# A change to a kernel

A Trainium2 kernel in Tile. Each change is traced through the code before it is run; then its result is given, and at the end why.

## The inputs

The reference program's inputs, by name, type and shape:

~~~text
x: float32 [128, 64, 128]
cond_1024: float32 [128, 128]
ctx_1024: float32 [128, 64, 128]
L0_xcond_adaln_w: float32 [128, 768]
L0_xcond_adaln_b: float32 [768]
L0_xcond_qkv_w: float32 [128, 384]
L0_xcond_qkv_b: float32 [384]
L0_xcond_sa_proj_w: float32 [128, 128]
L0_xcond_sa_proj_b: float32 [128]
L0_xcond_q_w: float32 [128, 128]
L0_xcond_q_b: float32 [128]
L0_xcond_kv_w: float32 [128, 256]
L0_xcond_kv_b: float32 [256]
L0_xcond_ca_proj_w: float32 [128, 128]
L0_xcond_ca_proj_b: float32 [128]
L0_xcond_fc1_w: float32 [128, 512]
L0_xcond_fc1_b: float32 [512]
L0_xcond_fc2_w: float32 [512, 128]
L0_xcond_fc2_b: float32 [128]
L1_xcond_Wq: float32 [128, 128]
L1_xcond_bq: float32 [128]
L1_xcond_Wkv: float32 [128, 256]
L1_xcond_bkv: float32 [256]
L1_xcond_Wp: float32 [128, 128]
L1_xcond_bp: float32 [128]
L1_xcond_Wss_q: float32 [128, 256]
L1_xcond_bss_q: float32 [256]
L1_xcond_Wss_kv: float32 [128, 256]
L1_xcond_bss_kv: float32 [256]
L2_xcond_W_mod: float32 [128, 768]
L2_xcond_b_mod: float32 [768]
L2_xcond_W_qkv: float32 [128, 384]
L2_xcond_b_qkv: float32 [384]
L2_xcond_W_proj: float32 [128, 128]
L2_xcond_b_proj: float32 [128]
L2_xcond_W_qc: float32 [128, 128]
L2_xcond_b_qc: float32 [128]
L2_xcond_W_kvc: float32 [128, 256]
L2_xcond_b_kvc: float32 [256]
L2_xcond_W_cproj: float32 [128, 128]
L2_xcond_b_cproj: float32 [128]
L2_xcond_W_mlp1: float32 [128, 512]
L2_xcond_b_mlp1: float32 [512]
L2_xcond_W_mlp2: float32 [512, 128]
L2_xcond_b_mlp2: float32 [128]
L3_xcond_ln_gamma: float32 [128]
L3_xcond_ln_beta: float32 [128]
L3_xcond_Wq: float32 [128, 128]
L3_xcond_Wk: float32 [128, 128]
L3_xcond_Wv: float32 [128, 128]
L3_xcond_router_W: float32 [384, 3]
L3_xcond_router_b: float32 [3]
L3_xcond_e_w1: float32 [3, 384, 256]
L3_xcond_e_b1: float32 [3, 256]
L3_xcond_e_w2: float32 [3, 256, 128]
L3_xcond_e_b2: float32 [3, 128]
L3_xcond_gate_w1: float32 [384, 128]
L3_xcond_gate_b1: float32 [128]
L3_xcond_gate_w2: float32 [128, 128]
L3_xcond_gate_b2: float32 [128]
L3_xcond_out_w: float32 [128, 128]
L3_xcond_out_b: float32 [128]
~~~

## The kernel

This version passes the check below.

~~~python
from contextlib import ExitStack
import concourse.bass as bass
import concourse.tile as tile
from concourse import mybir
from concourse.bass import ts
from concourse.masks import make_identity
from concourse._compat import with_exitstack
F32 = mybir.dt.float32
AF = mybir.ActivationFunctionType
ALU = mybir.AluOpType
AX = mybir.AxisListType
PSUM = bass.MemoryType.PSUM
P = 128
NST = 16
TT = 4
NB = 8
L = 64
NT = TT * P
HD = 8
_VECS = [
    ("L0_xcond_adaln_b", 6), ("L0_xcond_qkv_b", 3), ("L0_xcond_sa_proj_b", 1),
    ("L0_xcond_q_b", 1), ("L0_xcond_kv_b", 2), ("L0_xcond_fc1_b", 4), ("L0_xcond_fc2_b", 1),
    ("L1_xcond_bq", 1), ("L1_xcond_bkv", 2), ("L1_xcond_bss_q", 2), ("L1_xcond_bss_kv", 2),
    ("L2_xcond_b_mod", 6), ("L2_xcond_b_qkv", 3), ("L2_xcond_b_proj", 1),
    ("L2_xcond_b_qc", 1), ("L2_xcond_b_kvc", 2), ("L2_xcond_b_mlp1", 4), ("L2_xcond_b_mlp2", 1),
    ("L3_xcond_ln_gamma", 1), ("L3_xcond_ln_beta", 1), ("L3_xcond_e_b1", 6),
    ("L3_xcond_gate_b1", 1), ("L3_xcond_gate_b2", 1), ("L3_xcond_out_b", 1),
]
_NVEC = sum(n for _, n in _VECS)
_ROW = {}
for _name, _n in _VECS:
    _ROW[_name] = sum(n for _, n in _VECS[: len(_ROW)])
_WTS = {
    "L0_xcond_adaln_w": (1, 768), "L0_xcond_qkv_w": (1, 384), "L0_xcond_sa_proj_w": (1, 128),
    "L0_xcond_q_w": (1, 128), "L0_xcond_kv_w": (1, 256), "L0_xcond_ca_proj_w": (1, 128),
    "L0_xcond_fc1_w": (1, 512), "L0_xcond_fc2_w": (4, 128),
    "L1_xcond_Wss_q": (1, 256), "L1_xcond_Wss_kv": (1, 256), "L1_xcond_Wq": (1, 128),
    "L1_xcond_Wkv": (1, 256), "L1_xcond_Wp": (1, 128),
    "L2_xcond_W_mod": (1, 768), "L2_xcond_W_qkv": (1, 384), "L2_xcond_W_proj": (1, 128),
    "L2_xcond_W_qc": (1, 128), "L2_xcond_W_kvc": (1, 256), "L2_xcond_W_cproj": (1, 128),
    "L2_xcond_W_mlp1": (1, 512), "L2_xcond_W_mlp2": (4, 128),
    "L3_xcond_Wq": (1, 128), "L3_xcond_Wk": (1, 128), "L3_xcond_Wv": (1, 128),
    "L3_xcond_router_W": (3, 3), "L3_xcond_e_w1": (9, 256), "L3_xcond_e_w2": (6, 128),
    "L3_xcond_gate_w1": (3, 128), "L3_xcond_gate_w2": (1, 128), "L3_xcond_out_w": (1, 128),
}
_RAW = [
    "x", "cond_1024", "ctx_1024", *_WTS,
    "L0_xcond_ca_proj_b", "L1_xcond_bp", "L2_xcond_b_cproj", "L3_xcond_router_b", "L3_xcond_e_b2",
]
@with_exitstack
def tile_kernel(ctx: ExitStack, tc: tile.TileContext, a: dict, out: bass.AP):
    nc = tc.nc
    V, S, G, T = nc.vector, nc.scalar, nc.gpsimd, nc.tensor
    cp = ctx.enter_context(tc.tile_pool(name="cp", bufs=1))
    def const(shape, name):
        return cp.tile(shape, F32, tag=name, name=name)
    x_d = a["x"].rearrange("b n c -> (b n) c").rearrange("(s t p) c -> s p t c", t=TT, p=P)
    ctx_d = a["ctx_1024"].rearrange("b n c -> (b n) c").rearrange("(s t p) c -> s p t c", t=TT, p=P)
    out_d = out.rearrange("b n c -> (b n) c").rearrange("(s t p) c -> s p t c", t=TT, p=P)
    cond = const([P, P], "cond")
    nc.sync.dma_start(cond, a["cond_1024"])
    vec_rows = const([_NVEC, P], "vec_rows")
    nc.scalar.dma_start(vec_rows, a["vecs"])
    mask = const([P, 4], "mask")
    nc.scalar.dma_start(mask, a["mask"])
    w = {}
    def load_weights(prefix, pool=cp):
        for name, (k, n) in _WTS.items():
            if name.startswith(prefix):
                t = pool.tile([P, k, n], F32, tag=name, name=name)
                src = a[name]
                if len(src.shape) == 3:
                    src = src.rearrange("e c n -> (e c) n")
                nc.sync.dma_start(t, src.rearrange("(k p) n -> p k n", p=P))
                w[name] = t
    xs = [const([P, TT, P], f"x{s}") for s in range(NST)]
    def load_groups(which):
        for s in which:
            nc.sync.dma_start(xs[s], x_d[s])
    load_weights("L0_xcond_adaln")
    load_groups((0, 1))
    load_weights(("L0_xcond_qkv", "L0_xcond_sa"))
    load_groups((2, 3))
    load_weights(("L0_xcond_q_", "L0_xcond_kv", "L0_xcond_ca", "L0_xcond_f"))
    load_groups(range(4, NST))
    load_weights("L1")
    load_weights("L2")
    load_weights(("L3_xcond_W", "L3_xcond_r", "L3_xcond_g", "L3_xcond_o"))
    row_bias = {}
    for name, n in (("L0_xcond_ca_proj_b", P), ("L1_xcond_bp", P), ("L2_xcond_b_cproj", P), ("L3_xcond_router_b", 3)):
        t = const([P, n], name)
        nc.scalar.dma_start(t, a[name].rearrange("(o n) -> o n", o=1).broadcast_to([P, n]))
        row_bias[name] = t
    e_b2 = const([3, P], "e_b2")
    nc.scalar.dma_start(e_b2, a["L3_xcond_e_b2"])
    ident = const([P, P], "ident")
    make_identity(nc, ident)
    nhalf = const([P, TT], "nhalf")
    G.memset(nhalf, -0.5)
    stack = ExitStack()
    mp = stack.enter_context(tc.tile_pool(name="mp", bufs=1))
    dp = ctx.enter_context(tc.tile_pool(name="dp", bufs=1, space=bass.MemoryType.DRAM))
    pools = (
        stack.enter_context(tc.tile_pool(name="wk", bufs=2)),
        stack.enter_context(tc.tile_pool(name="mm", bufs=2, space=PSUM)),
        stack.enter_context(tc.tile_pool(name="sc", bufs=1, space=PSUM)),
        stack.enter_context(tc.tile_pool(name="pt", bufs=1, space=PSUM)),
    )
    def mm(name):
        return pools[1].tile([P, 512], F32, tag="mm", name=name)
    vbds = [mp.tile([P, NB, 8, 32], F32, tag=f"vbd{i}", name=f"vbd{i}") for i in range(2)]
    def clear(t):
        G.memset(t, 0.0)
        G.memset(t[0:L, :, :, 16:17], 1.0)
        G.memset(t[L:P, :, :, 17:18], 1.0)
    vec = const([P, _NVEC], "vec")
    vec1 = const([P, _NVEC], "vec1")
    condT = const([P, P], "condT")
    scT = const([P, P], "scT")
    mods = {}
    def col(name, i=0):
        r = _ROW[name] + i
        return vec[:, r : r + 1]
    proj_bias = {}
    def modulations(wname, bname, n, scales):
        mods[wname] = const([P, n, P], "mod_" + wname)
        def part(which):
            pm = mm("pm")
            for j, i in enumerate(which):
                T.matmul(pm[:, ts(j, P)], w[wname][:, 0, ts(i, P)], scT, start=True, stop=True)
            for j, i in enumerate(which):
                r = _ROW[bname] + i
                b = (vec1 if i in scales else vec)[:, r : r + 1]
                V.tensor_scalar_add(mods[wname][:, i, :], pm[:, ts(j, P)], b)
        return [lambda q=q: part(range(q, min(q + 2, n))) for q in range(0, n, 2)]
    def folded_column(wp, bp, bv, i):
        pb = mm("pb")
        T.matmul(pb[:, 0:1], w[wp][:, 0], col(bv, i), start=True, stop=True)
        t = const([P, 1], "pb_" + wp)
        V.tensor_add(t, pb[:, 0:1], col(bp))
        proj_bias[wp] = t
    gates = {}
    def gate_table(wmod, wp):
        table = dp.tile([2, P, P], F32, tag="gate_" + wp, name="gate_" + wp)
        rows = const([P, 2, P], "gate_rows")
        gb = const([P, P], "gate_bias")
        V.tensor_scalar_mul(gb, mods[wmod][:, 2, :], proj_bias[wp])
        pg = mm("pg")
        for i, src in enumerate((mods[wmod][:, 2, :], gb)):
            T.transpose(pg[:, ts(i, P)], src, ident)
        V.tensor_copy(rows, pg[:, 0 : 2 * P].rearrange("p (i c) -> p i c", i=2))
        nc.sync.dma_start(table.rearrange("i b c -> b i c"), rows)
        gates[wp] = table
    def folded_row(wp, bp, bv):
        bvs = const([P, P], "bvs")
        V.tensor_copy(bvs, col(bv, 1).broadcast_to([P, P]))
        pb = mm("pb")
        T.matmul(pb[:, :P], bvs, w[wp][:, 0], start=True, stop=True)
        V.tensor_add(row_bias[bp], row_bias[bp], pb[:, :P])
        proj_bias[wp] = row_bias[bp]
    def condition():
        pc = mm("pc")
        T.transpose(pc[:, :P], cond, ident)
        V.tensor_copy(condT, pc[:, :P])
        S.activation(scT, pc[:, :P], AF.Silu)
        pv = mm("pv")
        T.transpose(pv[:, :_NVEC], vec_rows, ident[:_NVEC, :_NVEC])
        V.tensor_copy(vec, pv[:, :_NVEC])
        V.tensor_scalar_add(vec1, vec, 1.0)
    first_mods = modulations("L0_xcond_adaln_w", "L0_xcond_adaln_b", 6, (1, 4))
    def first_tables():
        folded_column("L0_xcond_sa_proj_w", "L0_xcond_sa_proj_b", "L0_xcond_qkv_b", 2)
        gate_table("L0_xcond_adaln_w", "L0_xcond_sa_proj_w")
        folded_row("L0_xcond_ca_proj_w", "L0_xcond_ca_proj_b", "L0_xcond_kv_b")
    later_tables = [
        *modulations("L1_xcond_Wss_kv", "L1_xcond_bss_kv", 2, (0,)),
        *modulations("L1_xcond_Wss_q", "L1_xcond_bss_q", 2, (0,)),
        *modulations("L2_xcond_W_mod", "L2_xcond_b_mod", 6, (1, 4)),
        lambda: folded_row("L1_xcond_Wp", "L1_xcond_bp", "L1_xcond_bkv"),
        lambda: folded_column("L2_xcond_W_proj", "L2_xcond_b_proj", "L2_xcond_b_qkv", 2),
        lambda: gate_table("L2_xcond_W_mod", "L2_xcond_W_proj"),
        lambda: folded_row("L2_xcond_W_cproj", "L2_xcond_b_cproj", "L2_xcond_b_kvc"),
    ]
    def mod(name, i, s):
        return mods[name][:, i, ts(s, NB)].unsqueeze(2).broadcast_to([P, NB, L])
    def by_batch(t):
        return t.rearrange("p (b l) -> p b l", b=NB)
    ctx_rs = {eps: const([P, NST, TT], f"ctx_rs{i}") for i, eps in enumerate((1e-5, 1e-6))}
    ctx_nb = {eps: const([P, NST, TT], f"ctx_nb{i}") for i, eps in enumerate((1e-5, 1e-6))}
    def stats(pool, src, mv):
        st = pool.tile([P, TT, 6], F32, tag="st", name="st")
        for t in range(TT):
            V.bn_stats(st[:, t, :], src[:, t, :])
        for t in range(TT):
            V.bn_aggr(mv[:, t, :], st[:, t, :])
    def inv_std(pool, mv, eps, tag="rs"):
        rs = pool.tile([P, TT], F32, tag=tag, name=tag)
        return power(rs, mv, eps)
    def power(rs, mv, eps):
        G.tensor_scalar(rs, mv[:, :, 1], eps, 1.0, ALU.add, ALU.mult)
        G.tensor_tensor(rs, rs, nhalf, ALU.pow)
        return rs
    def stats_of(pool, src, eps):
        mv = pool.tile([P, TT, 2], F32, tag="mv", name="mv")
        stats(pool, src, mv)
        return mv, inv_std(pool, mv, eps)
    def transposed(psum, src):
        ps = psum.tile([P, 512], F32, tag="mm", name="psT")
        for t in range(TT):
            T.transpose(ps[:, ts(t, P)], src[:, t, :], ident)
        return ps
    def modulated(pool, ps, name, scale, shift, s, tag="xm"):
        xm = pool.tile([P, NT], F32, tag=tag, name=tag)
        V.tensor_tensor(by_batch(xm), by_batch(ps), mod(name, scale, s), ALU.mult)
        G.tensor_tensor(by_batch(xm), by_batch(xm), mod(name, shift, s), ALU.add)
        return xm
    def modulated_by_act(pool, ps, name, scale, shift, s, tag="xm"):
        xm = pool.tile([P, NT], F32, tag=tag, name=tag)
        for b in range(NB):
            k = NB * s + b
            S.activation(
                xm[:, ts(b, L)], ps[:, ts(b, L)], AF.Identity,
                bias=mods[name][:, shift, k : k + 1], scale=mods[name][:, scale, k : k + 1],
            )
        return xm
    def normed_by_pool(pool, src, mv, rs, tag):
        nmu = pool.tile([P, TT], F32, tag="nmu" + tag, name="nmu")
        G.tensor_scalar(nmu, mv[:, :, 0], -1.0, 0.0, ALU.mult, ALU.add)
        xn = pool.tile([P, TT, P], F32, tag=tag, name=tag)
        for t in range(TT):
            G.tensor_scalar(
                xn[:, t, :], src[:, t, :], nmu[:, t : t + 1], rs[:, t : t + 1], ALU.add, ALU.mult
            )
        return xn
    def copied(pool, ps, tag):
        t = pool.tile([P, NT], F32, tag=tag, name=tag)
        S.copy(t, ps)
        return t
    turn = [0]
    def prepare(pools, at):
        pool, psum = pools[:2]
        s, layer = at["s"], at["layer"]
        eps = 1e-5 if layer == "L1c" else 1e-6
        cross = layer[2] == "c"
        if cross:
            c = pool.tile([P, TT, P], F32, tag="c", name="c", bufs=3)
            nc.sync.dma_start(c, ctx_d[s])
        yield
        mv, rs = stats_of(pool, xs[s], eps)
        yield
        xn = normed_by_pool(pool, xs[s], mv, rs, "xn")
        if cross:
            cn = c
            if layer != "L0c":
                cn = pool.tile([P, TT, P], F32, tag="cn", name="cn", bufs=1)
                for t in range(TT):
                    S.activation(
                        cn[:, t, :], c[:, t, :], AF.Identity,
                        bias=ctx_nb[eps][:, s, t : t + 1], scale=ctx_rs[eps][:, s, t : t + 1],
                    )
        yield
        if layer == "L1c":
            kv_in = modulated_by_act(pool, transposed(psum, cn), "L1_xcond_Wss_kv", 0, 1, s, "cm")
        elif cross:
            kv_in = copied(pool, transposed(psum, cn), "cm")
        else:
            q_in = kv_in = modulated_by_act(pool, transposed(psum, xn), at["wmod"], 1, 0, s)
        yield
        if not cross:
            pass
        elif layer == "L1c":
            q_in = modulated(pool, transposed(psum, xn), "L1_xcond_Wss_q", 0, 1, s)
        else:
            q_in = copied(pool, transposed(psum, xn), "xm")
        yield
        pk = psum.tile([P, 512], F32, tag="mm", name="pk")
        T.matmul(pk, at["wk"], kv_in, start=True, stop=True)
        kT = pool.tile([P, NT], F32, tag="kT", name="kT")
        S.activation(kT, pk, AF.Identity, bias=at["bk"])
        i = turn[0] % 2
        turn[0] += 1
        vbd = vbds[i]
        kbd = pool.tile([P, 4, NB, L], F32, tag="kbd", name="kbd")
        for j in range(4):
            G.tensor_scalar(
                kbd[:, j], by_batch(kT), mask[:, j : j + 1], 1.0, ALU.mult, ALU.mult
            )
        yield
        pq = psum.tile([P, 512], F32, tag="mm", name="pq")
        T.matmul(pq, at["wq"], q_in, start=True, stop=True)
        qT = pool.tile([P, NT], F32, tag="qT", name="qT")
        S.activation(qT, pq, AF.Identity, bias=at["bq"])
        yield
        wv_pair = at["wv"].rearrange("p (i j d) -> p j i d", j=2, d=HD)
        pvv = psum.tile([P, NB, L], F32, tag="mm", name="pvv")
        for b in range(NB):
            for j in range(2):
                T.matmul(
                    pvv[ts(j, L), b, :], kv_in[:, ts(b, L)], wv_pair[:, j],
                    start=True, stop=True,
                )
        pv4 = pvv.rearrange("p b (i d) -> p b i d", d=HD)
        S.copy(vbd[0:L, :, :, 0:HD], pv4[0:L])
        S.copy(vbd[L:P, :, :, HD : 2 * HD], pv4[L:P])
        at.update(qT=qT, kbd=kbd, vbd=vbd)
    def scores(pools, at, u):
        pool, _, psc, _ = pools
        qT, kbd = at["qT"], at["kbd"]
        sc = psc.tile([P, 4, 512], F32, tag="sc", name="sc")
        for t2 in range(2):
            for h in range(2):
                b = 4 * u + 2 * t2 + h
                for g in range(4):
                    T.matmul(
                        sc[ts(h, L), g, ts(t2, 256)],
                        qT[ts(g, 32), ts(b, L)],
                        kbd[ts(g, 32), :, b, :],
                        start=True, stop=True,
                    )
        mx = pool.tile([P, 32], F32, tag="mx", name="mx")
        V.tensor_reduce(mx, sc.rearrange("p g (m k) -> p (g m) k", k=L), AX.X, ALU.max)
        e = pool.tile([P, 32, L], F32, tag="e", name="e")
        V.tensor_tensor(
            e, sc.rearrange("p g (m k) -> p (g m) k", k=L),
            mx.unsqueeze(2).broadcast_to([P, 32, L]), ALU.subtract,
        )
        return e
    def turned(pools, e, eT, gg):
        pp = pools[3].tile([P, 2, 512], F32, tag="pt", name="pp")
        e6 = e.rearrange("p (g t i j) k -> p g t i (j k)", g=4, t=2, i=2)
        for g2 in range(2):
            for i in range(2):
                for t2 in range(2):
                    for h in range(2):
                        T.transpose(
                            pp[:, h, ts(4 * g2 + 2 * i + t2, L)],
                            e6[ts(h, L), 2 * gg + g2, t2, i], ident[ts(h, L), ts(h, L)],
                        )
        S.activation(eT[:, gg], pp, AF.Exp, scale=HD ** -0.5)
    def weighted(pools, at, u, eT):
        pool, psum = pools[:2]
        po = psum.tile([P, 2, 256], F32, tag="mm", name="po")
        e7 = eT.rearrange("p a h (g i t q) -> p a h g i t q", g=2, i=2, t=2)
        for i in range(2):
            for t2 in range(2):
                for h in range(2):
                    for g in range(4):
                        T.matmul(
                            po[ts(g, 32), i, ts(2 * t2 + h, L)],
                            at["vbd"][:, 4 * u + 2 * t2 + h, 2 * g + i, :],
                            e7[:, g // 2, h, g % 2, i, t2, :],
                            start=True, stop=True,
                        )
        if u == 0:
            at["o"] = pool.tile([P, 2, NT], F32, tag="o", name="o")
        S.copy(at["o"][:, :, ts(u, 256)], po)
    def finish(pools, at):
        pool, psum = pools[:2]
        s, o = at["s"], at["o"]
        cross = at["layer"][2] == "c"
        sums = dp.tile([16, NT], F32, tag="sums", name="sums", bufs=2)
        for g in range(4):
            nc.sync.dma_start(
                sums[ts(g, 4), :].rearrange("(i j) t -> j i t", i=2),
                o[32 * g + 16 : 32 * g + 18, :, :],
            )
        rc = pool.tile([P, L], F32, tag="rc", name="rc")
        nc.sync.dma_start(rc, sums.rearrange("h (c t) -> (h c) t", t=L))
        for g in range(4):
            nc.sync.dma_start(o[32 * g + 16 : 32 * g + 32, 0, :], o[32 * g : 32 * g + 16, 1, :])
        yield
        V.reciprocal(rc, rc)
        recs = dp.tile([16, NT], F32, tag="recs", name="recs", bufs=2)
        nc.sync.dma_start(recs.rearrange("h (c t) -> (h c) t", t=L), rc)
        rb = pool.tile([P, NT], F32, tag="rb", name="rb", bufs=1)
        nc.sync.dma_start(rb, recs.unsqueeze(1).broadcast_to([16, HD, NT]))
        if not cross:
            gt = []
            for i in range(2):
                t = pool.tile([P, TT, P], F32, tag=f"gt{i}", name="gt")
                for h in range(2):
                    r = gates[at["wp"]][i].rearrange("(s t h) c -> s h t c", t=TT, h=2)[s, h]
                    nc.sync.dma_start(t[ts(h, L)], r.unsqueeze(0).broadcast_to([L, TT, P]))
                gt.append(t)
        yield
        oT = pool.tile([P, NT], F32, tag="oT", name="oT", bufs=1)
        G.tensor_tensor(oT, o[:, 0, :], rb, ALU.mult)
        bias = proj_bias[at["wp"]].unsqueeze(1).broadcast_to([P, TT, P]) if cross else gt[1]
        G.tensor_tensor(xs[s], xs[s], bias, ALU.add)
        yield
        py = psum.tile([P, TT, P], F32, tag="mm", name="py")
        for t in range(TT):
            T.matmul(py[:, t, :], oT[:, ts(t, P)], w[at["wp"]][:, 0], start=True, stop=True)
        if cross:
            V.tensor_add(xs[s], xs[s], py)
        else:
            y = pool.tile([P, TT, P], F32, tag="y", name="y")
            V.tensor_tensor(y, py, gt[0], ALU.mult)
            G.tensor_tensor(xs[s], xs[s], y, ALU.add)
    def attend(pools, ats):
        n = len(ats)
        prep = [prepare(pools, at) for at in ats]
        fin = [finish(pools, at) for at in ats]
        def go(gens, i):
            if 0 <= i < n:
                next(gens[i], None)
        def ahead(*which):
            for i in which:
                go(prep, i)
        heads = [
            lambda: ahead(0, 1, 2, 0, 1, 0, 1),
            lambda: ahead(0, 0, 0, 0, 0),
            lambda: ahead(2, 1, 1, 2, 3, 3),
        ]
        halves = [dict(at=at, u=u) for at in ats for u in range(2)]
        def step(k):
            i, u = divmod(k, 2)
            now, last, past = (
                halves[k - d] if 0 <= k - d < 2 * n else None for d in range(3)
            )
            if u == 0:
                go(prep, i + 4)
            if now:
                now["e"] = scores(pools, now["at"], now["u"])
            if last:
                last["eT"] = pools[0].tile([P, 2, 2, 512], F32, tag="eT", name="eT")
                turned(pools, last["e"], last["eT"], 0)
            if past:
                weighted(pools, past["at"], past["u"], past["eT"])
            if u == 0:
                go(fin, i - 3)
                go(prep, i + 1)
            else:
                go(prep, i + 1)
            if last:
                turned(pools, last["e"], last["eT"], 1)
            if u == 0:
                go(prep, i + 2)
                go(fin, i - 2)
                go(prep, i + 3)
            else:
                go(prep, i + 1)
                go(prep, i + 2)
                go(fin, i - 1)
                go(fin, i - 2)
                go(prep, i + 4)
        return heads, [lambda k=k: step(k) for k in range(2 * n + 5)]
    def attention_of(s, layer):
        if layer[2] == "s":
            wmod, wqkv, bqkv, wp = {
                "L0s": ("L0_xcond_adaln_w", "L0_xcond_qkv_w", "L0_xcond_qkv_b", "L0_xcond_sa_proj_w"),
                "L2s": ("L2_xcond_W_mod", "L2_xcond_W_qkv", "L2_xcond_b_qkv", "L2_xcond_W_proj"),
            }[layer]
            m = w[wqkv][:, 0]
            return dict(
                s=s, layer=layer, wmod=wmod, wp=wp, wq=m[:, 0:P], bq=col(bqkv, 0),
                wk=m[:, P : 2 * P], bk=col(bqkv, 1), wv=m[:, 2 * P : 3 * P],
            )
        wq, bq, wkv, bkv, wp = {
            "L0c": (
                "L0_xcond_q_w", "L0_xcond_q_b", "L0_xcond_kv_w", "L0_xcond_kv_b",
                "L0_xcond_ca_proj_w",
            ),
            "L1c": ("L1_xcond_Wq", "L1_xcond_bq", "L1_xcond_Wkv", "L1_xcond_bkv", "L1_xcond_Wp"),
            "L2c": (
                "L2_xcond_W_qc", "L2_xcond_b_qc", "L2_xcond_W_kvc", "L2_xcond_b_kvc",
                "L2_xcond_W_cproj",
            ),
        }[layer]
        m = w[wkv][:, 0]
        return dict(
            s=s, layer=layer, wp=wp, wq=w[wq][:, 0], bq=col(bq), wk=m[:, 0:P], bk=col(bkv, 0),
            wv=m[:, P : 2 * P],
        )
    def measure_context(s):
        pool = pools[0]
        c = pool.tile([P, TT, P], F32, tag="c", name="c", bufs=3)
        nc.sync.dma_start(c, ctx_d[s])
        mv = pool.tile([P, TT, 2], F32, tag="mvc", name="mvc")
        stats(pool, c, mv)
        nmu = pool.tile([P, TT], F32, tag="nmuc", name="nmuc")
        G.tensor_scalar(nmu, mv[:, :, 0], -1.0, 0.0, ALU.mult, ALU.add)
        for eps in ctx_rs:
            rs = power(ctx_rs[eps][:, s], mv, eps)
            G.tensor_tensor(ctx_nb[eps][:, s], nmu, rs, ALU.mult)
    def mlp(wmod, w1, b1, w2, b2, beside):
        pool, psum, psc, ppt = pools
        def measure(d):
            d["mv"], d["rs"] = stats_of(pool, xs[d["s"]], 1e-6)
        def norm(d):
            d["xn"] = normed_by_pool(pool, xs[d["s"]], d["mv"], d["rs"], "xn")
        def enter(d):
            d["xm"] = modulated(pool, transposed(psum, d["xn"]), wmod, 4, 3, d["s"])
            d["h"] = pool.tile([P, 4, NT], F32, tag="e", name="h")
        def hidden(d, f):
            if f == 0:
                d["ph"] = psc.tile([P, 4, 512], F32, tag="sc", name="ph")
            ph = d["ph"][:, f]
            T.matmul(ph, w[w1][:, 0, ts(f, P)], d["xm"], start=True, stop=True)
            S.activation(d["h"][:, f, :], ph, AF.Gelu_apprx_tanh, bias=col(b1, f))
        def output(d, f):
            if f == 0:
                if not pys:
                    pys.append(ppt.tile([P, 2, 512], F32, tag="pt", name="py"))
                d["py"] = pys[0][:, d["s"] % 2]
            T.matmul(d["py"], w[w2][:, f, :], d["h"][:, f, :], start=f == 0, stop=f == 3)
        def gate(d):
            d["y"] = pool.tile([P, NT], F32, tag="y", name="y")
            V.scalar_tensor_tensor(
                by_batch(d["y"]), by_batch(d["py"]), col(b2), mod(wmod, 5, d["s"]),
                ALU.add, ALU.mult,
            )
        def leave(d):
            pt = psum.tile([P, 512], F32, tag="mm", name="psB")
            for t in range(TT):
                T.transpose(pt[:, ts(t, P)], d["y"][:, ts(t, P)], ident)
            V.tensor_add(xs[d["s"]], xs[d["s"]], pt.rearrange("p (t c) -> p t c", t=TT))
        ds = [dict(s=s) for s in range(NST)]
        def go(f, j, *more):
            if 0 <= j < NST:
                f(ds[j], *more)
        pys = []
        def head():
            go(measure, 0)
            go(norm, 0)
            go(measure, 1)
        def turn(j):
            go(norm, j + 2)
            go(hidden, j, 0)
            go(output, j - 1, 0)
            go(enter, j + 1)
            go(hidden, j, 1)
            go(output, j - 1, 1)
            go(measure, j + 3)
            go(hidden, j, 2)
            go(output, j - 1, 2)
            if 0 <= j < NST:
                beside(j)
            go(hidden, j, 3)
            go(output, j - 1, 3)
            go(leave, j - 2)
            go(gate, j - 1)
        return head, [lambda j=j: turn(j) for j in range(-1, NST + 2)]
    def kept(shape, name, tag=None):
        return cp.tile(shape, F32, tag=tag or name, name=name)
    k3 = {}
    def l3_loads():
        pool = pools[0]
        e_w1 = a["L3_xcond_e_w1"].rearrange("e (k p) n -> p e k n", p=P)
        k3["w_1"] = kept([P, 3, 256], "w_1", "L0_xcond_adaln_w")
        k3["raw1"] = pool.tile([P, 6, 256], F32, tag="kbd", name="raw1")
        for ex in range(3):
            nc.sync.dma_start(k3["raw1"][:, 2 * ex : 2 * ex + 2], e_w1[:, ex, 1:3])
        k3["raw2"] = pool.tile([P, 6, P], F32, tag="eT", name="raw2")
        nc.sync.dma_start(
            k3["raw2"], a["L3_xcond_e_w2"].rearrange("e (k p) n -> p (e k) n", p=P)
        )
        for ex in range(3):
            nc.sync.dma_start(k3["w_1"][:, ex], e_w1[:, ex, 0])
        r = _ROW["L3_xcond_gate_b2"]
        k3["g_b2"] = kept([P, P], "g_b2")
        nc.sync.dma_start(k3["g_b2"], a["vecs"][r : r + 1, :].broadcast_to([P, P]))
        r = _ROW["L3_xcond_out_b"]
        k3["out_b"] = kept([1, P], "out_b")
        nc.sync.dma_start(k3["out_b"], a["vecs"][r : r + 1, :])
        k3["r_b"] = kept([P, 1], "r_b")
        G.memset(k3["r_b"], 0.0)
        for t in range(TT):
            nc.sync.dma_start(
                k3["r_b"][32 * t : 32 * t + 3, :],
                a["L3_xcond_router_b"].rearrange("(n o) -> n o", o=1),
            )
        k3["three"] = kept([1, TT, 32], "three")
        G.memset(k3["three"], 0.0)
        G.memset(k3["three"][:, :, 0:3], 1.0)
        k3["b2p"] = kept([P, TT, 32], "b2p")
        G.memset(k3["b2p"], 0.0)
        k3["rw"] = kept([P, 3, 32], "rw")
        G.memset(k3["rw"], 0.0)
        k3["b_2o"] = kept([P, TT, P], "b_2o", "L0_xcond_fc1_w")
        G.memset(k3["b_2o"], 0.0)
        for i in range(2):
            k3[f"pd{i}"] = kept([P, TT, P], f"pd{i}", ("L0_xcond_fc2_w", "L0_xcond_qkv_w")[i])
            G.memset(k3[f"pd{i}"], 0.0)
            k3[f"pr{i}"] = kept([P, TT, 32], f"pr{i}")
            G.memset(k3[f"pr{i}"], 0.0)
        k3["w_qk"] = kept([P, P], "w_qk")
        k3["w_gev"] = kept([P, P], "w_gev")
        k3["w_ev"] = kept([P, 3, 256], "w_ev", "L2_xcond_W_mod")
        k3["w_2o"] = kept([P, 6, P], "w_2o", "mod_L0_xcond_adaln_w")
        k3["ab"] = kept([P, 7, P], "ab")
        k3["ra"] = kept([P, NST, 2], "ra")
    def l3_turned():
        p = mm("ps")
        for i, n in enumerate("qkv"):
            T.transpose(p[:, ts(i, P)], w["L3_xcond_W" + n][:, 0], ident)
        T.transpose(p[:, 3 * P : 3 * P + 3], e_b2, ident[0:3, 0:3])
        k3["wT"] = pools[0].tile([P, 3, P], F32, tag="oT", name="wT", bufs=1)
        V.tensor_copy(k3["wT"], p[:, 0 : 3 * P].rearrange("p (i c) -> p i c", i=3))
        V.tensor_copy(
            k3["b2p"][:, :, 0:3], p[:, 3 * P : 3 * P + 3].unsqueeze(1).broadcast_to([P, TT, 3])
        )
    def l3_small():
        p, wT, rw = mm("ps"), k3["wT"], k3["rw"]
        T.matmul(p[:, 0:P], wT[:, 0], wT[:, 1], start=True, stop=True)
        T.matmul(
            p[:, P : 2 * P], wT[:, 2], w["L3_xcond_gate_w1"][:, 1, :], start=True, stop=True
        )
        T.matmul(
            p[:, 2 * P : 2 * P + 3], wT[:, 2], w["L3_xcond_router_W"][:, 1, :],
            start=True, stop=True,
        )
        V.tensor_copy(k3["w_qk"], p[:, 0:P])
        V.tensor_copy(k3["w_gev"], p[:, P : 2 * P])
        V.tensor_copy(rw[:, 1, 0:3], p[:, 2 * P : 2 * P + 3])
        V.tensor_copy(rw[:, 0, 0:3], w["L3_xcond_router_W"][:, 0, :])
        V.tensor_copy(rw[:, 2, 0:3], w["L3_xcond_router_W"][:, 2, :])
    def l3_evidence(exs):
        p = mm("ps")
        for i, ex in enumerate(exs):
            T.matmul(
                p[:, ts(i, 256)], k3["wT"][:, 2], k3["raw1"][:, 2 * ex, :], start=True, stop=True
            )
        for i, ex in enumerate(exs):
            V.tensor_copy(k3["w_ev"][:, ex, :], p[:, ts(i, 256)])
    def l3_second(qs, part):
        p, n = mm("ps"), len(qs)
        if part == 0:
            for i, q in enumerate(qs):
                T.transpose(p[:, ts(i, P)], k3["raw2"][:, q, :], ident)
            k3["w2T"] = pools[0].tile([P, 4, P], F32, tag="o", name="w2T")
            dst = k3["w2T"][:, 0:n]
        else:
            for i, q in enumerate(qs):
                T.matmul(
                    p[:, ts(i, P)], k3["w2T"][:, i], w["L3_xcond_out_w"][:, 0],
                    start=True, stop=True,
                )
            dst = k3["w_2o"][:, qs[0] : qs[0] + n]
        V.tensor_copy(dst, p[:, 0 : n * P].rearrange("p (i c) -> p i c", i=n))
    def l3_bias():
        p = mm("ps")
        T.matmul(
            p[:, :P], k3["b2p"].rearrange("p t e -> p (t e)"), w["L3_xcond_out_w"][:, 0],
            start=True, stop=False,
        )
        T.matmul(
            p[:, :P], k3["three"].rearrange("p t e -> p (t e)"), k3["out_b"],
            start=False, stop=True,
        )
        for t in range(TT):
            V.tensor_copy(k3["b_2o"][ts(t, 32), t, :], p[ts(t, 32), :P])
    def l3_anchor(qs):
        p = mm("ps")
        for i, q in enumerate(qs):
            if q < 6:
                lhs = k3["raw1"][:, 2 * (q // 2) + 1, ts(q % 2, P)]
            else:
                lhs = w["L3_xcond_gate_w1"][:, 2, :]
            T.matmul(p[:, ts(i, P)], lhs, condT, start=True, stop=True)
        for i, q in enumerate(qs):
            b = col("L3_xcond_e_b1", q) if q < 6 else col("L3_xcond_gate_b1")
            V.tensor_scalar_add(k3["ab"][:, q, :], p[:, ts(i, P)], b)
    def l3_router():
        p = mm("ps")
        for t in range(TT):
            T.matmul(
                p[ts(t, 32), 0:32], k3["rw"][:, 2, :],
                condT.rearrange("c (s b) -> c s b", b=NB)[:, :, 2 * t : 2 * t + 2],
                start=True, stop=True,
            )
        V.tensor_scalar_add(k3["ra"].rearrange("p s b -> p (s b)"), p[:, 0:32], k3["r_b"])
    l3_parts = [
        l3_loads, l3_turned, l3_small, lambda: l3_evidence((0, 1)), lambda: l3_evidence((2,)),
        lambda: l3_second((0, 1, 2, 3), 0), lambda: l3_second((0, 1, 2, 3), 1),
        lambda: l3_second((4, 5), 0), lambda: l3_second((4, 5), 1), l3_bias,
        lambda: l3_anchor((0, 1)), lambda: l3_anchor((2, 3)), lambda: l3_anchor((4, 5, 6)),
        l3_router,
    ]
    groups = range(NST)
    def stages():
        first, steps_1 = attend(
            pools, [attention_of(s, layer) for layer in ("L0s", "L0c") for s in groups]
        )
        second, steps_2 = attend(
            pools, [attention_of(s, layer) for layer in ("L1c", "L2s", "L2c") for s in groups]
        )
        def beside_0(j):
            measure_context(j)
            if j < len(later_tables):
                later_tables[j]()
        def beside_2(j):
            if j == 0 or 0 < j - 2 < len(l3_parts):
                l3_parts[max(j - 2, 0)]()
        head_0, turns_0 = mlp(
            "L0_xcond_adaln_w", "L0_xcond_fc1_w", "L0_xcond_fc1_b", "L0_xcond_fc2_w",
            "L0_xcond_fc2_b", beside_0,
        )
        head_2, turns_2 = mlp(
            "L2_xcond_W_mod", "L2_xcond_W_mlp1", "L2_xcond_b_mlp1", "L2_xcond_W_mlp2",
            "L2_xcond_b_mlp2", beside_2,
        )
        last = 4
        def side_by_side(xs_, ys_):
            for i in range(max(len(xs_), len(ys_))):
                for z in (xs_, ys_):
                    if i < len(z):
                        z[i]()
        condition()
        clear(vbds[0])
        first[0]()
        clear(vbds[1])
        first_mods[0]()
        first[1]()
        first[2]()
        steps_1[0]()
        first_mods[1]()
        first_mods[2]()
        first_tables()
        for f in steps_1[1:-last]:
            f()
        head_0()
        side_by_side(steps_1[-last:], turns_0[:last])
        for f in turns_0[last:-2]:
            f()
        side_by_side(second, turns_0[-2:])
        for f in steps_2[:-last]:
            f()
        head_2()
        side_by_side(steps_2[-last:], turns_2[:last])
        for f in turns_2[last:]:
            f()
    with tc.manual_schedule():
        stages()
    stack.close()
    def layer_3(pool, pmm, ph_pool, po_pool):
        def mm(name):
            return pmm.tile([P, 512], F32, tag="mm", name=name)
        def sb(shape, tag, bufs=2):
            return pool.tile(shape, F32, tag=tag, name=tag, bufs=bufs)
        def load(d):
            s = d["s"]
            d["c"] = sb([P, TT, P], "c", 3)
            nc.sync.dma_start(d["c"], ctx_d[s])
            d["mv"], d["rs"] = stats_of(pool, xs[s], 1e-5)
        def norm(d):
            d["xn"] = normed_by_pool(pool, xs[d["s"]], d["mv"], d["rs"], "xn")
        def nx(d):
            ps = transposed(pmm, d["xn"])
            d["nx"] = sb([P, NT], "nx", 3)
            S.activation(
                d["nx"], ps, AF.Identity, bias=col("L3_xcond_ln_beta"),
                scale=col("L3_xcond_ln_gamma"),
            )
        def context(d):
            ps = transposed(pmm, d["c"])
            d["cT"] = sb([P, NT], "cT")
            S.copy(d["cT"], ps)
        def queries(d):
            ps = mm("pq")
            T.matmul(ps, k3["w_qk"], d["nx"], start=True, stop=True)
            d["qT"] = sb([P, NT], "qT")
            S.copy(d["qT"], ps)
        def score(d):
            ps = mm("psc")[:, : TT * L].rearrange("p (t k) -> p t k", t=TT)
            for t in range(TT):
                for h in range(2):
                    r = ts(2 * t + h, L)
                    T.matmul(ps[ts(h, L), t, :], d["qT"][:, r], d["cT"][:, r], start=True, stop=True)
            mx = sb([P, TT], "mx")
            V.tensor_reduce(mx, ps, AX.X, ALU.max)
            e = d["e"] = sb([P, TT, L], "e")
            V.tensor_tensor(e, ps, mx.unsqueeze(2).broadcast_to([P, TT, L]), ALU.subtract)
        def weights(d):
            e = d["e"]
            S.activation(e, e, AF.Exp, scale=P ** -0.5)
            sm = sb([P, TT], "sm")
            V.tensor_reduce(sm, e, AX.X, ALU.add)
            V.reciprocal(sm, sm)
            pd = d["pd"] = k3["pd%d" % (d["s"] % 2)]
            for h in range(2):
                r = ts(h, L)
                G.tensor_tensor(
                    pd[r, :, r], e[r], sm[r].unsqueeze(2).broadcast_to([L, TT, L]), ALU.mult
                )
        def turn_weights(d):
            ps = transposed(pmm, d["pd"])
            d["pT"] = sb([P, NT], "pT")
            S.copy(d["pT"], ps)
        def evidence(d):
            ps = mm("pu")
            for t in range(TT):
                T.matmul(
                    ps[:, ts(t, P)], d["c"][:, t, :], d["pT"][:, ts(t, P)], start=True, stop=True
                )
            d["u"] = sb([P, NT], "u", 3)
            S.copy(d["u"], ps)
        def router(d):
            ps = mm("pr")
            for i, src in enumerate((d["nx"], d["u"])):
                for t in range(TT):
                    T.matmul(
                        ps[ts(t, 32), 0:P], k3["rw"][:, i, :], src[:, ts(t, P)],
                        start=i == 0, stop=i == 1,
                    )
            d["lgT"] = sb([P, 2, L], "lgT")
            V.tensor_tensor(
                d["lgT"], ps[:, 0:P].rearrange("p (h l) -> p h l", h=2),
                k3["ra"][:, d["s"], :].unsqueeze(2).broadcast_to([P, 2, L]), ALU.add,
            )
        def logits(d):
            ps = mm("pl")
            T.transpose(ps[:, 0:P], d["lgT"].rearrange("p h l -> p (h l)"), ident)
            lv = ps[:, 0:P].rearrange("p (t e) -> p t e", t=TT)[:, :, 0:3]
            lm = sb([P, TT], "lm")
            V.tensor_reduce(lm, lv, AX.X, ALU.max)
            d["lg"] = sb([P, TT, 3], "lg")
            V.tensor_tensor(d["lg"], lv, lm.unsqueeze(2).broadcast_to([P, TT, 3]), ALU.subtract)
        def shares(d):
            lg = d["lg"]
            S.activation(lg, lg, AF.Exp)
            lm = sb([P, TT], "ls")
            V.tensor_reduce(lm, lg, AX.X, ALU.add)
            V.reciprocal(lm, lm)
            pr = d["pr"] = k3["pr%d" % (d["s"] % 2)]
            V.tensor_tensor(
                pr[:, :, 0:3], lg, lm.unsqueeze(2).broadcast_to([P, TT, 3]), ALU.mult
            )
        def turn_shares(d):
            ps = mm("pp")
            T.transpose(ps[:, 0:P], d["pr"].rearrange("p t e -> p (t e)"), ident)
            d["prT"] = sb([P, P], "prT")
            S.copy(d["prT"], ps[:, 0:P])
        def hidden(d, q):
            ps = ph_pool.tile([P, 512], F32, tag="ph", name="ph")
            if q < 6:
                wn = k3["w_1"][:, q // 2, ts(q % 2, P)]
                we = k3["w_ev"][:, q // 2, ts(q % 2, P)]
            else:
                wn, we = w["L3_xcond_gate_w1"][:, 0, :], k3["w_gev"]
            T.matmul(ps, wn, d["nx"], start=True, stop=False)
            T.matmul(ps, we, d["u"], start=False, stop=True)
            h = sb([P, NT], f"h{q}")
            V.tensor_tensor(
                by_batch(h), by_batch(ps),
                k3["ab"][:, q, ts(d["s"], NB)].unsqueeze(2).broadcast_to([P, NB, L]), ALU.add,
            )
            S.activation(h, h, AF.Silu)
            d[q] = h
        def gate(d):
            ps = mm("pg")
            for t in range(TT):
                T.matmul(
                    ps[:, ts(t, P)], d[6][:, ts(t, P)], w["L3_xcond_gate_w2"][:, 0],
                    start=True, stop=True,
                )
            g = d["g"] = sb([P, TT, P], "g")
            V.tensor_tensor(
                g, ps.rearrange("p (t c) -> p t c", t=TT),
                k3["g_b2"].unsqueeze(1).broadcast_to([P, TT, P]), ALU.add,
            )
            S.activation(g, g, AF.Tanh, scale=0.5)
            G.tensor_scalar(g, g, 0.5, 0.5, ALU.mult, ALU.add)
            d["acc"] = sb([P, TT, P], "acc")
        def output(d, t):
            po = po_pool.tile([P, 4, P], F32, tag="po", name="po")
            for ex in range(3):
                for r in range(2):
                    q = 2 * ex + r
                    T.matmul(
                        po[:, ex, :], d[q][:, ts(t, P)], k3["w_2o"][:, q, :], start=r == 0, stop=r == 1
                    )
            T.matmul(po[:, 3, :], d["prT"], k3["b_2o"][:, t, :], start=True, stop=True)
            acc = d["acc"][:, t, :]
            S.activation(acc, po[:, 0, :], AF.Identity, scale=d["pr"][:, t, 0:1])
            for ex in (1, 2):
                V.scalar_tensor_tensor(
                    acc, po[:, ex, :], d["pr"][:, t, ex : ex + 1], acc, ALU.mult, ALU.add
                )
            V.tensor_add(acc, po[:, 3, :], acc)
        def store(d):
            acc = d["acc"]
            G.tensor_tensor(acc, acc, d["g"], ALU.mult)
            G.tensor_tensor(acc, acc, xs[d["s"]], ALU.add)
            nc.sync.dma_start(out_d[d["s"]], acc)
        ds = [dict(s=s) for s in range(NST)]
        def go(f, j, *more):
            if 0 <= j < NST:
                f(ds[j], *more)
        go(load, 0)
        go(norm, 0)
        go(load, 1)
        for j in range(-2, NST):
            a_, b_, c_ = j, j + 1, j + 2
            go(norm, c_ + 1)
            go(hidden, a_, 6)
            go(turn_weights, b_)
            go(hidden, a_, 0)
            go(nx, c_)
            go(hidden, a_, 1)
            go(evidence, b_)
            go(hidden, a_, 2)
            go(context, c_)
            go(hidden, a_, 3)
            go(router, b_)
            go(hidden, a_, 4)
            go(queries, c_)
            go(hidden, a_, 5)
            go(logits, b_)
            go(score, c_)
            go(load, c_ + 2)
            go(gate, a_)
            go(output, a_, 0)
            go(shares, b_)
            go(weights, c_)
            go(output, a_, 1)
            go(output, a_, 2)
            go(turn_shares, b_)
            go(output, a_, 3)
            go(store, a_)
    with ExitStack() as stack:
        pool = stack.enter_context(tc.tile_pool(name="wk", bufs=2))
        pmm = stack.enter_context(tc.tile_pool(name="mm", bufs=3, space=PSUM))
        ph_pool = stack.enter_context(tc.tile_pool(name="ph", bufs=3, space=PSUM))
        po_pool = stack.enter_context(tc.tile_pool(name="po", bufs=2, space=PSUM))
        with tc.manual_schedule():
            layer_3(pool, pmm, ph_pool, po_pool)
def kernel(**inputs):
    import numpy as _np
    import concourse.bacc as _bacc
    import concourse.tile as _tile
    from concourse import mybir as _mybir
    from concourse.bass_utils import run_bass_kernel_spmd as _run
    given = {name: _np.ascontiguousarray(inputs[name]) for name in _RAW}
    given["vecs"] = _np.concatenate([_np.asarray(inputs[n]).reshape(-1, P) for n, _ in _VECS])
    given["mask"] = _np.repeat(_np.tile(_np.eye(4, dtype=_np.float32), (4, 1)), HD, axis=0)
    nc = _bacc.Bacc("TRN2", target_bir_lowering=False, num_devices=1)
    arrays, args = {}, {}
    for name, v in given.items():
        arrays[f"in_{name}_dram"] = v
        args[name] = nc.dram_tensor(
            f"in_{name}_dram", v.shape, _mybir.dt.from_np(v.dtype), kind="ExternalInput"
        ).ap()
    shape = given["x"].shape
    out = nc.dram_tensor("out_0_dram", shape, F32, kind="ExternalOutput").ap()
    with _tile.TileContext(nc) as tc:
        tile_kernel(tc, args, out)
    r = _run(nc, [arrays], core_ids=[0])
    return r.results[0]["out_0_dram"]
~~~

## The check

Each version is built for the chip and then run in the instruction-level simulator with its race detector on. The run must end, and the outputs must be finite and agree with the reference within bounds. A version can fail by a data race, a semaphore race, a deadlock, NaN or inf, wrong values, a read of memory that it has not written, or a refusal by the build. The simulator fills memory that was never written with NaN and refuses most reads of bytes that still belong to an earlier tile. Tile gives a tile its slot at its first write; tiles of one tag take their slots in the order in which the code first writes them, while other ready work may be reordered; a deadlock over slots is found when the kernel is built.

## Change 1, to the kernel above

~~~diff
--- before.py
+++ after.py
@@ -100,12 +100,25 @@
     stack = ExitStack()
     mp = stack.enter_context(tc.tile_pool(name="mp", bufs=1))
     dp = ctx.enter_context(tc.tile_pool(name="dp", bufs=1, space=bass.MemoryType.DRAM))
-    pools = (
+    pools = [
         stack.enter_context(tc.tile_pool(name="wk", bufs=2)),
         stack.enter_context(tc.tile_pool(name="mm", bufs=2, space=PSUM)),
-        stack.enter_context(tc.tile_pool(name="sc", bufs=1, space=PSUM)),
-        stack.enter_context(tc.tile_pool(name="pt", bufs=1, space=PSUM)),
-    )
+        None,
+        None,
+    ]
+    psum_of = [None]
+    def take_psum(*which):
+        if psum_of[0] is not None:
+            psum_of[0].close()
+        psum_of[0] = ExitStack()
+        for i, (name, bufs) in enumerate(which):
+            pools[2 + i] = psum_of[0].enter_context(
+                tc.tile_pool(name=name, bufs=bufs, space=PSUM)
+            )
+    def psum_for_attention():
+        take_psum(("sc", 1), ("pt", 1))
+    def psum_for_mlp():
+        take_psum(("ph", 4), ("py", 2))
     def mm(name):
         return pools[1].tile([P, 512], F32, tag="mm", name=name)
     vbds = [mp.tile([P, NB, 8, 32], F32, tag=f"vbd{i}", name=f"vbd{i}") for i in range(2)]
@@ -358,6 +371,14 @@
         pool, psum = pools[:2]
         s, o = at["s"], at["o"]
         cross = at["layer"][2] == "c"
+        if not cross:
+            gt = []
+            for i in range(2):
+                t = pool.tile([P, TT, P], F32, tag=f"gt{i}", name="gt")
+                for h in range(2):
+                    r = gates[at["wp"]][i].rearrange("(s t h) c -> s h t c", t=TT, h=2)[s, h]
+                    nc.sync.dma_start(t[ts(h, L)], r.unsqueeze(0).broadcast_to([L, TT, P]))
+                gt.append(t)
         sums = dp.tile([16, NT], F32, tag="sums", name="sums", bufs=2)
         for g in range(4):
             nc.sync.dma_start(
@@ -374,14 +395,6 @@
         nc.sync.dma_start(recs.rearrange("h (c t) -> (h c) t", t=L), rc)
         rb = pool.tile([P, NT], F32, tag="rb", name="rb", bufs=1)
         nc.sync.dma_start(rb, recs.unsqueeze(1).broadcast_to([16, HD, NT]))
-        if not cross:
-            gt = []
-            for i in range(2):
-                t = pool.tile([P, TT, P], F32, tag=f"gt{i}", name="gt")
-                for h in range(2):
-                    r = gates[at["wp"]][i].rearrange("(s t h) c -> s h t c", t=TT, h=2)[s, h]
-                    nc.sync.dma_start(t[ts(h, L)], r.unsqueeze(0).broadcast_to([L, TT, P]))
-                gt.append(t)
         yield
         oT = pool.tile([P, NT], F32, tag="oT", name="oT", bufs=1)
         G.tensor_tensor(oT, o[:, 0, :], rb, ALU.mult)
@@ -408,9 +421,11 @@
             for i in which:
                 go(prep, i)
         heads = [
-            lambda: ahead(0, 1, 2, 0, 1, 0, 1),
-            lambda: ahead(0, 0, 0, 0, 0),
-            lambda: ahead(2, 1, 1, 2, 3, 3),
+            lambda: ahead(0, 1, 2),
+            lambda: ahead(0),
+            lambda: ahead(1, 0),
+            lambda: ahead(0, 0, 1, 2),
+            lambda: ahead(0, 1, 1, 2, 0, 0, 3, 3),
         ]
         halves = [dict(at=at, u=u) for at in ats for u in range(2)]
         def step(k):
@@ -474,7 +489,7 @@
         )
     def measure_context(s):
         pool = pools[0]
-        c = pool.tile([P, TT, P], F32, tag="c", name="c", bufs=3)
+        c = pool.tile([P, TT, P], F32, tag="cm", name="c")
         nc.sync.dma_start(c, ctx_d[s])
         mv = pool.tile([P, TT, 2], F32, tag="mvc", name="mvc")
         stats(pool, c, mv)
@@ -484,25 +499,22 @@
             rs = power(ctx_rs[eps][:, s], mv, eps)
             G.tensor_tensor(ctx_nb[eps][:, s], nmu, rs, ALU.mult)
     def mlp(wmod, w1, b1, w2, b2, beside):
-        pool, psum, psc, ppt = pools
+        pool, psum = pools[:2]
         def measure(d):
             d["mv"], d["rs"] = stats_of(pool, xs[d["s"]], 1e-6)
         def norm(d):
             d["xn"] = normed_by_pool(pool, xs[d["s"]], d["mv"], d["rs"], "xn")
         def enter(d):
             d["xm"] = modulated(pool, transposed(psum, d["xn"]), wmod, 4, 3, d["s"])
-            d["h"] = pool.tile([P, 4, NT], F32, tag="e", name="h")
         def hidden(d, f):
             if f == 0:
-                d["ph"] = psc.tile([P, 4, 512], F32, tag="sc", name="ph")
-            ph = d["ph"][:, f]
+                d["h"] = pool.tile([P, 4, NT], F32, tag="e", name="h")
+            ph = pools[2].tile([P, 512], F32, tag="ph", name="ph")
             T.matmul(ph, w[w1][:, 0, ts(f, P)], d["xm"], start=True, stop=True)
             S.activation(d["h"][:, f, :], ph, AF.Gelu_apprx_tanh, bias=col(b1, f))
         def output(d, f):
             if f == 0:
-                if not pys:
-                    pys.append(ppt.tile([P, 2, 512], F32, tag="pt", name="py"))
-                d["py"] = pys[0][:, d["s"] % 2]
+                d["py"] = pools[3].tile([P, 512], F32, tag="py", name="py")
             T.matmul(d["py"], w[w2][:, f, :], d["h"][:, f, :], start=f == 0, stop=f == 3)
         def gate(d):
             d["y"] = pool.tile([P, NT], F32, tag="y", name="y")
@@ -519,18 +531,20 @@
         def go(f, j, *more):
             if 0 <= j < NST:
                 f(ds[j], *more)
-        pys = []
-        def head():
-            go(measure, 0)
-            go(norm, 0)
-            go(measure, 1)
+        heads = [
+            lambda: go(measure, 0),
+            lambda: go(norm, 0),
+            lambda: go(measure, 1),
+            lambda: (go(enter, 0), go(norm, 1)),
+            lambda: go(measure, 2),
+        ]
         def turn(j):
             go(norm, j + 2)
             go(hidden, j, 0)
             go(output, j - 1, 0)
-            go(enter, j + 1)
             go(hidden, j, 1)
             go(output, j - 1, 1)
+            go(enter, j + 1)
             go(measure, j + 3)
             go(hidden, j, 2)
             go(output, j - 1, 2)
@@ -538,9 +552,9 @@
                 beside(j)
             go(hidden, j, 3)
             go(output, j - 1, 3)
+            go(gate, j - 1)
             go(leave, j - 2)
-            go(gate, j - 1)
-        return head, [lambda j=j: turn(j) for j in range(-1, NST + 2)]
+        return heads, [lambda j=j: turn(j) for j in range(NST + 2)]
     def kept(shape, name, tag=None):
         return cp.tile(shape, F32, tag=tag or name, name=name)
     k3 = {}
@@ -674,8 +688,8 @@
         l3_loads, l3_turned, l3_small, lambda: l3_evidence((0, 1)), lambda: l3_evidence((2,)),
         lambda: l3_second((0, 1, 2, 3), 0), lambda: l3_second((0, 1, 2, 3), 1),
         lambda: l3_second((4, 5), 0), lambda: l3_second((4, 5), 1), l3_bias,
-        lambda: l3_anchor((0, 1)), lambda: l3_anchor((2, 3)), lambda: l3_anchor((4, 5, 6)),
-        l3_router,
+        lambda: l3_anchor((0, 1)), lambda: l3_anchor((2, 3)),
+        lambda: (l3_anchor((4, 5, 6)), l3_router()),
     ]
     groups = range(NST)
     def stages():
@@ -690,48 +704,62 @@
             if j < len(later_tables):
                 later_tables[j]()
         def beside_2(j):
-            if j == 0 or 0 < j - 2 < len(l3_parts):
-                l3_parts[max(j - 2, 0)]()
-        head_0, turns_0 = mlp(
+            if j == 0 or 0 < j - 3 < len(l3_parts):
+                l3_parts[max(j - 3, 0)]()
+        heads_0, turns_0 = mlp(
             "L0_xcond_adaln_w", "L0_xcond_fc1_w", "L0_xcond_fc1_b", "L0_xcond_fc2_w",
             "L0_xcond_fc2_b", beside_0,
         )
-        head_2, turns_2 = mlp(
+        heads_2, turns_2 = mlp(
             "L2_xcond_W_mod", "L2_xcond_W_mlp1", "L2_xcond_b_mlp1", "L2_xcond_W_mlp2",
             "L2_xcond_b_mlp2", beside_2,
         )
-        last = 4
-        def side_by_side(xs_, ys_):
-            for i in range(max(len(xs_), len(ys_))):
-                for z in (xs_, ys_):
-                    if i < len(z):
-                        z[i]()
+        last = 5
+        def into_mlp(steps, heads, turns):
+            n = len(heads)
+            for f, g in zip(steps[-last - 2 - n : -last - 2], heads):
+                f()
+                g()
+            for f in steps[-last - 2 : -last + 1]:
+                f()
+            psum_for_mlp()
+            for f, g in zip(turns, steps[-last + 1 :]):
+                f()
+                g()
+            return turns[last - 1 :]
         condition()
         clear(vbds[0])
         first[0]()
         clear(vbds[1])
         first_mods[0]()
-        first[1]()
-        first[2]()
+        for f in first[1:]:
+            f()
+        psum_for_attention()
         steps_1[0]()
         first_mods[1]()
         first_mods[2]()
         first_tables()
-        for f in steps_1[1:-last]:
+        n = last + 2 + len(heads_0)
+        for f in steps_1[1:-n]:
             f()
-        head_0()
-        side_by_side(steps_1[-last:], turns_0[:last])
-        for f in turns_0[last:-2]:
+        rest = into_mlp(steps_1, heads_0, turns_0)
+        n_ = len(second)
+        for f in rest[: -2 - n_]:
             f()
-        side_by_side(second, turns_0[-2:])
-        for f in steps_2[:-last]:
+        for f, g in zip(rest[-2 - n_ : -2], second):
             f()
-        head_2()
-        side_by_side(steps_2[-last:], turns_2[:last])
-        for f in turns_2[last:]:
+            g()
+        rest[-2]()
+        psum_for_attention()
+        steps_2[0]()
+        rest[-1]()
+        for f in steps_2[1:-n]:
+            f()
+        for f in into_mlp(steps_2, heads_2, turns_2):
             f()
     with tc.manual_schedule():
         stages()
+    psum_of[0].close()
     stack.close()
     def layer_3(pool, pmm, ph_pool, po_pool):
         def mm(name):
~~~

### Trace

1. Hunks in order.
- H1: `pools` becomes a list; slots 2 and 3 are opened by `take_psum`: `sc`/`pt` (bufs 1) for attention, `ph` (4) and `py` (2) for the MLP.
- H2/H3: the `gt0`/`gt1` loads move from the second segment of `finish` to the first.
- H4: attention heads are split into five, with a new order of `prepare` segments.
- H5: `c` of `measure_context` moves from tag `c` (3 slots) to tag `cm` (2 slots).
- H6: `h` (tag `e`) is made in `hidden` at f=0; `ph` is one bank per f, `py` one bank per group.
- H7: five MLP heads; turns start at 0; `enter` later; `gate` now precedes `leave` (tag `y`, 2 slots).
- H8: `l3_router` joins the last anchor part; `beside_2` shifts by one.
- H9: new interleave in `stages`, `last = 5`, `psum_of[0].close()`.

2. PSUM banks. `mm` 2 + `sc` 4 + `pt` 2 = 8; `mm` 2 + `ph` 4 + `py` 2 = 8. The earlier pair is closed before the next opens. With n=32 there are 69 steps; the last `scores` is step 63, the last `turned` step 64. `into_mlp` runs steps 57–61 with heads, then `steps[-7:-4]` = 62–64, then `psum_for_mlp()`. Steps 65–68 use only `mm`. No `sc` or `pt` tile outlives its pool.

3. Tag `y` (H7). The line `d["y"] = pool.tile([P, NT], F32, tag="y", name="y")` has no `bufs`, so pool `wk` gives 2 slots. Readers: the transposes in `leave`. Turn j writes y(j−1) in `gate`, then reads y(j−2) in `leave`. Turn 1: y0, slot A. Turn 2: y1, slot B, then `leave(0)` frees A. Turn 3: y2 needs A, freed in turn 2. Turn 16: y15 needs the slot of y13, freed in turn 15. Both slots are now full at each `gate`, so any other `y` tile matters. `finish` makes `y` only when `not cross`. The tails beside the turns are L0c (ats 16–31) and L2c (ats 32–47), both cross; the last L0s `finish` ends near step 36. Step 0 of `steps_2` runs no `finish`. Two slots suffice.

4. Tags `gt0`, `gt1`, 2 slots each (H2). `finish(a)` segments: first at step 2a+3, second 2a+4, third 2a+5, fourth 2a+6. `gt1` is read in the third, `gt0` in the fourth. gt0(a+2) is written at step 2a+7, after gt0(a) is read at 2a+6. `gates[...]` for L0s is set by `first_tables()` after step 0, before step 3; for L2s by `later_tables[7]` in turn 7. The DRAM table has its writer earlier in the code, and Tile tracks it.

5. Heads (H4). Segment counts: prep0 1+1+1+2+3 = 8, prep1 1+1+1+2 = 5, prep2 3, prep3 2, equal to the old 8, 5, 3, 2. `first_mods[0]` (mods 0, 1) precedes the fourth segment of prep0 in head 2. Tag `xn`: xn0 (head 1), xn1 (head 2), xn2 in head 4; for cross layers xn0 is read in segment 5 (head 3), earlier. Tag `cn` (1 slot): cn0 head 1; head 2 is `ahead(1, 0)`, so segment 3 of prep1 comes before segment 4 of prep0. In the self layer `first` this is harmless. In `second` the layer is L1c: head 0 gives prep0 segment 1, head 1 segment 2 (stats), so the count is corrected: segment 2 is head 1, segment 3 is head 2.

6. Recount. prep0: seg1 h0, seg2 h1, seg3 h2, seg4–5 h3, seg6 h4 first, seg7–8 h4. prep1: seg1 h0, seg2 h2, seg3 h3 (after prep0 seg4–5), seg4–5 h4. prep2: seg1 h0, seg2 h3, seg3 h4 after prep1 seg4–5. So cn0 is read (seg4) before cn1 is written, cn1 before cn2. `cn` closes. For `first`: `xm` 0 in h3, `xm` 1 in h4, last read at seg8; two slots. In `second`, prep3 seg1 needs a `c` slot of 3: c0 was read in seg3. Closed.

7. `second` beside the MLP tail. `rest = turns[4:]`, 14 turns (4–17). `rest[:-7]` = 4–10; turns 11–15 are paired with heads 0–4; then turn 16, step 0, turn 17. Tag `xn` (2 slots) is shared. Turn j writes xn(j+2), reads xn(j+1) in `enter`. Turn 13: writes M15, reads M14; M15 stays live. Head 2: A0 written, two live. Turn 14: `norm(16)` is skipped, `enter(15)` frees M15. Head 3: A0 read in seg5, A1 written. Head 4: A1 read, A2 written. Two suffice.

8. Tag `cm` (H5), 2 slots, 2048 B per partition in both shapes. `measure_context(j)` writes and reads its tile within turn j. Turn 14 c14; head 3 cm0 (read by `pk` at seg6 and `pvv` at seg8); turn 15 c15 takes the other slot and frees it; head 4 order `0, 1, 1, 2, 0, 0`: cm1 takes that slot, cm0 live until seg8. Two live. At the start, turns 0–3 run beside steps 65–68, where every `prepare` is done. `ctx_rs[:, s]` for s=0..2 come from turns 0–2.

9. Tag `xm` at the tail. xm(j) is made in turn j−1, read through `hidden(j,3)`. Turn 14 makes M15; M14 freed. Head 3 seg5 makes A0 (`modulated`, tag `xm`): two live. Turn 15 frees M15. Head 4: A1 made, A0 read at seg7. Fits. In turn j, xm(j+1) is written while xm(j) is live: two.

10. MLP heads beside steps 57–61 (i=28–30). `xs[0..2]` under L0c (ats 16–18) end at steps 38–42. Tag `xn`: seg3 of prep(a) is at step 2a−6 (`i + 3`), seg5 at 2a−3. A31: written 56, read 59; A30: written 54, read 57. After step 58 `norm(0)`: A31, M0 live. After step 60 `enter(0)` frees M0, `norm(1)`. Turn 0 writes M2 with M1 live. Fits. Tag `xm`: A31 written 59, read at seg7 (step 2a−1 = 61); A30 written 57, read 59. M0 after step 60: two live. Tags `mv`/`rs`: seg2 at step 2a−7, so A31 at 55, read 56; then M0, M1, M2 after M0 is read; M3 in turn 0 after `norm(2)`. Fits.

11. `xs` order. `measure(3)` in turn 0; xs[15] ends at step 68 (after turn 3), measured in turn 12. `second` reads xs[0..3], left in turns 2–5. Step 0 starts prep4, steps later reach xs[14], xs[15] after turns 16, 17.

12. Tag `e`. h(j) written turn j, read turn j+1; e63 is read by step 64. Step 0 of `steps_2` makes e0 after turn 16 freed h15.

13. Pool switch after turn 16: py15 is read in `gate(15)`; turn 17 only runs `leave(15)` on `mm`. `py`: py(j−1) starts with `start=f == 0` in its own bank.

14. `beside_2`. 13 parts; j=4..15 gives parts 1–12. `l3_loads` in turn 0 takes `kbd` and `eT` slots; eT63 is live until step 65, one slot is free. `w2T` (tag `o`) comes in turn 8, after all `finish`. `wT` (tag `oT`, 1 slot) in turn 4 follows step 68. `l3_router` reads `rw` from part 2.

15. Weighing. No tag exceeds its slots and no read precedes its writer. The tightest points are `y` with `gate` before `leave`, closed by the `if cross` branch in `finish`, and the PSUM pool switch, closed by `steps[-last - 2 : -last + 1]`. How the builder treats pools opened inside `manual_schedule` is not printed. The forecast is a pass.

Verdict before the run: it passes the check (chance of passing: 66 in 100).

### Result

The version passed the check. It also gave the right result on a Trainium2 chip.

## Why change 1 passed

A near version deadlocked:

~~~text
DeadlockException: Deadlock detected!
Tile wT_24514 (needed by I-24515, InstTensorCopy from kernel.py::612) is waiting for a slot of tag 'oT' of pool 'wk' (bufs=1); all of that tag's slots are held by oT_24464.
Tile py_24529 (needed by I-24530, InstMatmult from kernel.py::406) is waiting for a slot of tag 'mm' of pool 'mm' (bufs=2); all of that tag's slots are held by psB_24523, ps_24509.
If the tiles on a line above must be live at the same time, raise bufs= for their tag or give some of them another tag.
  line 973, in kernel: with _tile.TileContext(nc) as tc:
~~~

From that version to this one:

~~~diff
--- before.py
+++ after.py
@@ -422,9 +422,9 @@
                 go(prep, i)
         heads = [
-            lambda: ahead(0, 1, 2, 0),
-            lambda: ahead(0, 1),
-            lambda: ahead(1, 2),
-            lambda: ahead(0, 0, 2, 3),
-            lambda: ahead(0, 1, 1, 0, 0, 3),
+            lambda: ahead(0, 1, 2),
+            lambda: ahead(0),
+            lambda: ahead(1, 0),
+            lambda: ahead(0, 0, 1, 2),
+            lambda: ahead(0, 1, 1, 2, 0, 0, 3, 3),
         ]
         halves = [dict(at=at, u=u) for at in ats for u in range(2)]
@@ -507,6 +507,7 @@
         def enter(d):
             d["xm"] = modulated(pool, transposed(psum, d["xn"]), wmod, 4, 3, d["s"])
-            d["h"] = pool.tile([P, 4, NT], F32, tag="e", name="h")
         def hidden(d, f):
+            if f == 0:
+                d["h"] = pool.tile([P, 4, NT], F32, tag="e", name="h")
             ph = pools[2].tile([P, 512], F32, tag="ph", name="ph")
             T.matmul(ph, w[w1][:, 0, ts(f, P)], d["xm"], start=True, stop=True)
@@ -688,6 +689,6 @@
         lambda: l3_second((0, 1, 2, 3), 0), lambda: l3_second((0, 1, 2, 3), 1),
         lambda: l3_second((4, 5), 0), lambda: l3_second((4, 5), 1), l3_bias,
-        lambda: l3_anchor((0, 1)), lambda: l3_anchor((2, 3)), lambda: l3_anchor((4, 5, 6)),
-        l3_router,
+        lambda: l3_anchor((0, 1)), lambda: l3_anchor((2, 3)),
+        lambda: (l3_anchor((4, 5, 6)), l3_router()),
     ]
     groups = range(NST)
@@ -704,6 +705,6 @@
                 later_tables[j]()
         def beside_2(j):
-            if j == 0 or 0 < j - 2 < len(l3_parts):
-                l3_parts[max(j - 2, 0)]()
+            if j == 0 or 0 < j - 3 < len(l3_parts):
+                l3_parts[max(j - 3, 0)]()
         heads_0, turns_0 = mlp(
             "L0_xcond_adaln_w", "L0_xcond_fc1_w", "L0_xcond_fc1_b", "L0_xcond_fc2_w",
~~~

The tightest place is tag `oT`, which has one slot (`bufs=1`), shared by `oT` in `finish` and `wT` in `l3_turned`. `steps_2` has 48 attentions and 101 steps. The last `oT` is written at step 99 and read by the `py` matmuls at step 100. `into_mlp` pairs turns 0 to 3 with steps 97 to 100, each turn first, so `oT` is held throughout turn 3.

With `j - 2`, `l3_turned` runs in turn 3. `V.tensor_copy(k3["wT"], ...)` waits for the slot that `oT_24464` holds and keeps `ps_24509` live. `leave` takes the other `mm` slot as `psB_24523`; its `V.tensor_add` likely queues behind that copy, since `stages()` runs inside `tc.manual_schedule()`, where each engine issues its instructions in the order written. `py_24529`, whose matmuls would free `oT`, gets no `mm` slot.

The rule comes from the message: tiles of one tag that are live together need a slot each. `l3_parts[max(j - 3, 0)]()` moves `l3_turned` to turn 4, after step 100. Merging `l3_router` leaves 13 parts, so j=4 to 15 still reaches part 12. The kernel before change 1 also had `j - 2`, but its turns began at -1, so `side_by_side` ran step 100 before the turn with j=2.

The trace in hindsight. Step 14 decided it: `wT` comes in turn 4, after the last `finish`. Its numbers are those of `steps_1`, while `beside_2` runs beside `steps_2`: "eT63 is live until step 65" is eT95 until step 97, and "follows step 68" is step 100. Step 5 has "fourth segment of prep0 in head 2" (head 3) and "xn0 (head 1), xn1 (head 2)" (heads 2 and 3). It also has "cn0 head 1" (head 2) and takes prep1's segment in head 2 for its third, where it is the second. Step 6 corrected all of these. Step 15 named `y` and the pool switch as tightest and left out `oT`, which has one turn of margin. Its open doubt, pools opened inside `manual_schedule`, rested on unprinted builder code; the build accepted them and the chip run was right.

To carry over. When a change shifts how two phases interleave, list every tag that both phases use, single-slot tags first. Using that phase's own step count, check that the old tile's last reader is written before the new tile's first write.
